# A change to a kernel

A Trainium2 kernel in raw Bass. Each change is traced through the code before it is run; then its result is given, and at the end why.

## The inputs

The reference program's inputs, by name, type and shape:

~~~text
x: float32 [12500, 64]
src: int32 [400000]
dst: int32 [400000]
edge_attr_32: float32 [400000, 32]
L0_gnn_W1: float32 [96, 64]
L0_gnn_b1: float32 [64]
L0_gnn_g1: float32 [64]
L0_gnn_be1: float32 [64]
L0_gnn_W2: float32 [64, 64]
L0_gnn_b2: float32 [64]
L0_gnn_Wu: float32 [128, 64]
L0_gnn_bu: float32 [64]
L0_gnn_gn: float32 [64]
L0_gnn_bn: float32 [64]
L1_gnn_W1: float32 [64, 256]
L1_gnn_b1: float32 [256]
L1_gnn_W2: float32 [256, 64]
L1_gnn_b2: float32 [64]
~~~

## The kernel

This version passes the check below. Parts that the changes do not touch are left out, as marked.

~~~python
import concourse.bass as bass
from concourse import mybir
from contextlib import ExitStack
def build_gnn(nc, x, src, dst, src_rows, dst_rows, dst_heads, head_cols, edge_pairs, edge_last, W1, b1, g1, be1, W2, b2, Wu, bu, gn, bn, M1, c1, M2, c2, out):
    f32, bf16, i32, i16 = mybir.dt.float32, mybir.dt.bfloat16, mybir.dt.int32, mybir.dt.int16
    ALU = mybir.AluOpType
    ACT = mybir.ActivationFunctionType
    X = mybir.AxisListType.X
    XY = mybir.AxisListType.XY
    EPS = 1e-5
    N, F = x.shape
    ED = edge_last.shape[1]
    BLOCKS, BC = src.shape[1], src.shape[2]
    EB = 128 * BC
    UN = 5
    ROUNDS = BLOCKS // UN
    WIN = 64
    WINDOWS = -(-N // WIN)
    H = M1.shape[1]
    HS = H // 128
    TP = max(t for t in range(1, 129) if N % t == 0)
    T = N // TP
    Q = 4
# ... lines 24 to 26 left out
    PAIRS = -(-BC // 2)
    E = BLOCKS * EB
    COLS = E // 128
    SLOTS = 64
    NT = -(-N // 128)
# ... lines 32 to 36 left out
    KC = COLS // 125
    KP = COLS // CHUNKS
    GP = 8
    GPS = 64 // GP
    GW = 128
# ... lines 42 to 45 left out
    with ctx:
        def sb(name, shape, dt=f32):
            return ctx.enter_context(nc.sbuf_tensor(name, shape, dt))
        def region(name, size):
            left = [sb(name, [128, size // 4]), 0]
            def view(shape, dt=f32):
                count = 1
                for n in shape[1:]:
                    count *= n
                words = (count * (2 if dt == bf16 else 4) + 3) // 4
                part = left[0][0:shape[0], left[1]:left[1] + words]
                left[1] += words
                assert left[1] <= size // 4, (name, left[1] * 4, size)
                if dt != f32:
                    part = part.bitcast(dt)[:, 0:count]
                if len(shape) > 2:
                    names = "abcd"[:len(shape) - 1]
                    part = part.rearrange(f"p ({' '.join(names)}) -> p {' '.join(names)}",
                                          **{k: n for k, n in zip(names[:-1], shape[1:-1])})
                return part
            def again(keep=0):
                left[1] = keep // 4
            return view, again
        def sem(name):
            return ctx.enter_context(nc.semaphore(name))
        ptab = nc.dram_tensor("layer0_rows", (N, F), f32, kind="Internal").ap()
# ... lines 72 to 75 left out
        src_all = sb("src_all", [128, BLOCKS, BC], i16)
        rel_all = sb("rel_all", [128, BLOCKS, BC], bf16)
        base_int = sb("base_int", [1, BLOCKS], i32)
# ... lines 79 to 104 left out
        ident = sb("ident", [128, 128])
        winf = sb("winf", [128, WIN], bf16)
# ... lines 107 to 111 left out
        gat = sb("gat", [128, UN, BC, F])
        oh = sb("oh", [128, UN, BC, WIN])
        st = sb("st", [128, UN, 3, BC])
        XB = T * F * 4
        UPD = XB + 5 * CH * F * 4 + 2 * Q * TP * 4
        SETUP = UPD + Q * F * 4
        CNT = 2 * GW * T * 2
        L1B = CNT + 3 * F * 4 + 2 * GP * (128 + 2 * T) * 2
        view, again = region("node_buffers", max(SETUP + 4 * (COLS + 1) + 2 * COLS + 2 + 3 * 4 * KP + 1024, XB + 3 * HS * Q * TP * 4,
# ... lines 121 to 128 left out
        again(XB + 3 * CH * F * 4 + 2 * Q * TP * 4)
        upd = view([TP, CH, F])
        rest = view([TP, CH, F])
        again(XB)
        iot = view([128, 128], i32)
        wint = view([128, WIN], i32)
# ... lines 135 to 140 stand in the diff
        cnt = view([128, 2, GW * T], bf16)
        raw = view([128, 3 * F])
        ohl = view([128, 2, GP // 2, 128, 2], bf16)
        ohk = view([128, 2, GP // 2, 2 * T, 2], bf16)
        keyl = view([128, TILES, 64], bf16)
        keyh = view([128, TILES, 64], bf16)
        again(UPD)
        slot_test = [view([128, 16, SLOTS], bf16) for _ in range(2)]
        again(SETUP)
# ... lines 150 to 156 left out
        again(SETUP)
        eq23 = [view([128, COLS], bf16) for _ in range(2)]
        again(SETUP)
        hol = view([125, 2, HQ // 2, 128, 2], bf16)
        hoh = view([125, 2, HQ // 2, NT, 2], bf16)
        view, again = region("edge_buffers", max(3 * F * T * 2, 38400))
        dst_all = view([128, BLOCKS, BC], i32)
        heads = view([128, BLOCKS, BC], i32)
        src_raw = view([128, BLOCKS, BC], i32)
        b2part = view([1, 3, F], bf16)
        b2left = view([1, 2, F])
        again(2 * COLS * 4)
# ... lines 169 to 171 left out
        key_cnt = view([125, HEAD * KC], bf16)
        key_lo = view([125, HEAD * KC], bf16)
        key_hi = view([125, HEAD * KC], bf16)
        tcol = view([128, 1])
        carry = view([NT, NT])
# ... lines 177 to 183 stand in the diff
        again()
# ... lines 185 to 190 stand in the diff
        xtab_t = xtab.rearrange("(t p) f -> p t f", p=TP)
        htab_t = htab.rearrange("(t p) f -> p t f", p=TP)
        def bcast(a, n):
            return a.unsqueeze(2).broadcast_to([a.shape[0], a.shape[1], n])
        def per_tile(a, n):
            return a.unsqueeze(1).broadcast_to([a.shape[0], n, a.shape[1]])
        NORM = 15
        def wait(eng, semaphore, value):
            if not isinstance(value, int) or value > 0:
                eng.wait_ge(semaphore, value)
        def repeated(eng, count, body, lead=1):
            for g in range(lead):
                body(g)
            with eng.Fori(lead, count) as g:
                body(g)
        turns = {}
        def wait_alone(eng, name):
            if name not in turns:
                turns[name] = sem(f"turns_of_{name}")
            eng.sem_inc(turns[name], 1)
        HALF = 6
        RSTD = 12
        def rstd_step(v, k, total, y, t):
            if k == 0:
                return v.tensor_scalar(total, total, 1.0 / F, EPS, ALU.mult, ALU.add)
            if k == 1:
                return v.tensor_scalar(t.bitcast(i32), total.bitcast(i32), 1, None, ALU.logical_shift_right)
            if k == 2:
                return v.tensor_scalar(y.bitcast(i32), t.bitcast(i32), -1.0, float(0x5F3759DF), ALU.mult, ALU.add)
# ... lines 220 to 223 left out
            return v.scalar_tensor_tensor(y, t, 1.5, y, ALU.add, ALU.mult)
        def rstd(v, total, y, t, step, base):
            for k in range(RSTD):
                if k:
                    v.wait_ge(step, base + k)
                rstd_step(v, k, total, y, t).then_inc(step, 1)
            v.wait_ge(step, base + RSTD)
# ... lines 231 to 276 left out
        with nc.Block() as block:
# ... lines 278 to 334 left out
            def _(pool):
                pool.iota(iot[:, :], [[1, 128]], base=0, channel_multiplier=-1).then_inc(s_iota, 1)
                pool.iota(wint[:, :], [[1, WIN]], base=0, channel_multiplier=0).then_inc(s_iota, 1)
# ... lines 338 to 374 left out
            def _(v):
# ... lines 376 to 451 left out
                def column_keys():
                    v.wait_ge(s_cnt, HEAD)
                    v.wait_ge(s_headk, 16)
                    v.tensor_copy(key_cnt[:, :], zp[1][0:125, 0:HEAD * KC]).then_inc(s_hk, 1)
                    for w in range(HEAD):
                        v.tensor_scalar(node[:, w, :], head_k[:, :], float(w), None, ALU.add).then_inc(s_hk, 1)
                    v.wait_ge(s_hk, 1 + HEAD)
                    v.tensor_scalar(node_hi[:, :, :], node[:, :, :], 1.0 / 128, -63.5 / 128, ALU.mult, ALU.add).then_inc(s_hk, 1)
                    v.wait_ge(s_hk, 2 + HEAD)
                    v.tensor_scalar(node_hi[:, :, :], node_hi[:, :, :], float(3 << 22), float(3 << 22),
                                    ALU.add, ALU.subtract).then_inc(s_hk, 1)
                    v.wait_ge(s_hk, 3 + HEAD)
                    v.scalar_tensor_tensor(key_lo[:, :].rearrange("p (w k) -> p w k", w=HEAD), node_hi[:, :, :], -128.0,
                                           node[:, :, :], ALU.mult, ALU.add).then_inc(s_hk, 1)
# ... lines 466 to 501 left out
                v.tensor_copy(deg[:, :], zp[0][:, 0:NT]).then_inc(s_deg, 1)
                v.wait_ge(s_deg, 1)
                v.tensor_reduce(worst[:, 4:5], deg[:, :], X, ALU.max).then_inc(s_test, 1)
                v.wait_ge(s_tot, 1)
                v.tensor_copy(tcol[0:NT, :], zp[1][0:NT, 0:1]).then_inc(s_deg, 1)
# ... lines 507 to 509 left out
                for k, least in ((1, HEAD), (3, WIN), (4, SLOTS + 1)):
                    v.tensor_scalar(worst[:, k:k + 1], worst[:, k:k + 1], 1.0 - least, None, ALU.add).then_inc(s_test, 1)
                v.wait_ge(s_test, 9)
                v.tensor_reduce(worst[:, 5:6], worst[:, 0:5], X, ALU.max).then_inc(s_test, 1)
                v.wait_ge(s_tot, 2)
                v.tensor_copy(off_i[:, :], ag[1][:, 0:NT]).then_inc(s_deg, 1)
                v.wait_ge(s_wt, 1)
                v.tensor_reduce(worst_row[:, :], ag[0][0:1, 0:128], X, ALU.max).then_inc(s_test, 1)
# ... lines 518 to 520 left out
                v.tensor_copy(gb[:, :, :], zp[0][:, 0:3 * F].rearrange("p (k f) -> p k f", k=3)).then_inc(s_dstep, 1)
            @block.scalar
            def _(a):
                def square(g):
                    wait(a, s_cen, 2 * g + 1)
                    a.activation(sqc[:, :, :], xc[:, :, :], ACT.Square).then_inc(s_sqd, 1)
# ... lines 527 to 530 left out
                def columns(g, q):
# ... lines 532 to 534 left out
                    a.activation(cols[:, q % 2, :], tp[q % 2][:, 0:Q * TP], ACT.Copy).then_inc(s_cp, 1)
                def table_rows(g, q):
                    wait(a, s_pr, BQ * g + q + 1)
                    wait(a, s_ps[q], 16 * g)
                    a.activation(prow[:, q * Q:(q + 1) * Q, :],
                                 mp[q % 2][0:TP, 0:Q * F].rearrange("p (t f) -> p t f", t=Q),
                                 ACT.Copy).then_inc(s_prc, 1)
                def step(g):
                    last = g - 1
                    for q in range(BQ):
                        if q == min(2, BQ - 1) and g < CHUNKS:
                            square(g)
                        if g > 0:
                            columns(last, q)
                            if q:
                                table_rows(last, q - 1)
                    if g > 0:
                        table_rows(last, BQ - 1)
                    if g < CHUNKS:
                        relu(g)
                    if g == 1:
                        a.wait_ge(s_srcl, 16)
                        a.activation(src_all[:, :, :], src_raw[:, :, :], ACT.Copy).then_inc(s_src, 1)
                a.wait_ge(s_const, 15)
                for g in range(CHUNKS + 1):
                    step(g)
            @block.tensor
            def _(pe):
# ... lines 563 to 565 left out
                def turn(g, q):
                    wait(pe, s_cp, BQ * g + max(q - 1, 0))
                    for t in range(Q):
                        mm = pe.transpose(tp[q % 2][:, t * TP:(t + 1) * TP], hpad[:, q * Q + t, :],
                                          ident[0:TP, 0:TP])
                    mm.then_inc(s_tr, 1)
                def column_counts(w):
                    pe.wait_ge(s_eq, w + 1)
                    for k in range(KC):
                        mm = pe.matmul(zp[1][0:125, w * KC + k:w * KC + k + 1], eqs[w % 4][:, k * 125:(k + 1) * 125],
                                       one_col[:, :], start=True, stop=True)
                    mm.then_inc(s_cnt, 1)
                def column_products(i):
                    last = HEAD * KC // HQ - 1
                    pe.wait_ge(s_hoh, 3 * i + 3)
                    for q in range(HQ):
                        mm = pe.matmul(zp[0][:, 0:NT], hol[:, i % 2, q // 2, :, q % 2], hoh[:, i % 2, q // 2, :, q % 2],
                                       start=(i == 0 and q == 0), stop=(i == last and q == HQ - 1))
                    mm.then_inc(s_hist, 1)
# ... lines 585 to 589 left out
                def chunk(g):
                    wait(pe, s_pad, g + 1)
                    turn(g, 0)
                    for q in range(BQ):
# ... lines 594 to 597 left out
                        pe.matmul(mp[q % 2][0:TP, 0:Q * F], ones[:, 0:TP], b1q[:, :, :].rearrange("o t f -> o (t f)"),
                                  start=True, stop=False)
                        for t in range(Q):
                            mm = pe.matmul(mp[q % 2][0:TP, t * F:(t + 1) * F], cols[F:2 * F, q % 2, t * TP:(t + 1) * TP],
                                           w1n[F:2 * F, :], start=False, stop=(t == Q - 1))
                        mm.then_inc(s_pr, 1)
# ... lines 604 to 611 left out
                pe.matmul(zp[1][0:NT, 0:1], deg[:, :], onesm[:, 0:1], start=True, stop=True).then_inc(s_tot, 1)
                pe.matmul(ag[1][:, 0:NT], tri[:, :], deg[:, :], start=True, stop=False)
                pe.matmul(zp[0][:, 0:3 * F], ones[:, :], rows[:, 2:5, :].rearrange("o k f -> o (k f)"),
                          start=True, stop=True).then_inc(s_bp, 1)
                pe.wait_ge(s_deg, 3)
                pe.matmul(ag[1][:, 0:NT], onesm[0:NT, :], carry[:, :], start=False, stop=True).then_inc(s_tot, 1)
                pe.wait_ge(s_test, 10)
                pe.transpose(ag[0][0:1, 0:128], worst[:, 5:6], ident[:, :]).then_inc(s_wt, 1)
        def gather(pool, table, n, j, done):
            for c in range(BC):
# ... lines 622 to 641 stand in the diff
                mm = pe.matmul(o[:, k * 128:(k + 1) * 128], hT[:, j, k * 128:(k + 1) * 128], w2d[:, :],
                               start=False, stop=(k == PAIRS - 1), skip_group_check=True)
            if BC % 2:
                k = BC // 2
# ... lines 646 to 654 stand in the diff
            return v.tensor_tensor(oh[:, j, :, :], per_tile(winf[:, :], BC), bcast(rel, WIN), ALU.is_equal)
        def block_of(t, n):
            return t[:, n, :] if isinstance(n, int) else t[:, bass.ds(n, 1), :].rearrange("p o c -> p (o c)")
        def load_edges(sp, n, j, done):
            def of(t):
                return t[n, :, :] if isinstance(n, int) else t[bass.ds(n, 1), :, :].rearrange("o k e -> (o k) e")
            sp.dma_start(ea[:, j, 0:(BC // 2) * 128], of(edge_pairs)).then_inc(done, 16)
# ... lines 662 to 686 stand in the diff
        g_ea = [sem(f"l0_edges_loaded{j}") for j in range(UN)]
        g_gat = [sem(f"rows_gathered{j}") for j in range(UN)]
        g_ep = sem("l0_edge_products")
        g_z = sem("l0_z_ready")
        g_sq = sem("l0_z_squared")
        g_red = sem("l0_squares_summed")
        g_ra = sem("l0_rstd_first_steps")
        g_rb = sem("l0_rstd_last_steps")
        g_n = sem("l0_z_normalised")
        g_t = sem("l0_z_transposed")
        g_h = sem("l0_hidden_ready")
        g_m = sem("l0_second_products")
        g_msg = sem("l0_messages_ready")
# ... lines 700 to 779 stand in the diff
                    if there(n):
                        wait(v, g_ra if k else g_red, n * HALF + k if k else n + 1)
                        rstd_step(v, k, st[:, s, 0, :], st[:, s, 1, :], st[:, s, 2, :]).then_inc(g_ra, 1)
                def last_step(k, s, n):
# ... lines 784 to 802 stand in the diff
                    if there(n3):
                        wait(v, g_sum, n3 + 1 - UN)
                        one_hot(v, s3, block_of(rel_all, n3)).then_inc(g_oh, 1)
                    last_step(2, s2, n2)
                    first_step(2, s1, n1)
# ... lines 808 to 831 stand in the diff
            x_done, x_idx, x_gat, x_rel = map(gsem, ("block_done", "index_ready", "rows_gathered", "window_steps"))
            x_oh, x_sum, x_add = map(gsem, ("one_hot_ready", "window_summed", "sums_added"))
            if layer == 0:
                x_ea, x_ep, x_z, x_sq, x_st = map(gsem, ("edges_loaded", "edge_products", "z_ready", "squared", "rstd_steps"))
                x_n, x_t, x_h, x_m, x_msg = map(gsem, ("normalised", "transposed", "hidden_ready", "second_products", "messages_ready"))
            x_dst = gsem("dst_loaded")
            def sync(sp):
                with sp.Fori(0, BLOCKS) as n:
                    sp.wait_ge(x_done, n + 1)
                    sp.dma_start(dst_n[:, :], block_of(dst, n)).then_inc(x_dst, 16)
                    if layer == 0:
                        load_edges(sp, n, 0, x_ea)
            def gpsimd(pool):
                with pool.Fori(0, BLOCKS) as n:
                    pool.wait_ge(x_idx, n + 1)
                    wait_alone(pool, "gpsimd")
                    gather(pool, table, n, 0, x_gat)
            def scalar(a):
                with a.Fori(0, BLOCKS) as n:
                    a.wait_ge(x_done, n + 1)
                    indices(a, n, 0).then_inc(x_idx, 1)
                    if layer == 0:
                        a.wait_ge(x_z, n + 1)
                        a.activation(sq[:, 0, :, :], gat[:, 0, :, :], ACT.Square).then_inc(x_sq, 1)
                        a.wait_ge(x_t, n + 1)
                        a.activation(hT[:, 0, :], tp[0][:, 0:PAIRS * 128], ACT.Silu,
                                     bias=gcol[:, 1:2], scale=gcol[:, 0:1]).then_inc(x_h, 1)
                        a.wait_ge(x_m, n + 1)
                        a.activation(msg[:, 0, :, :], mp[0][:, 0:BC * F].rearrange("p (c f) -> p c f", c=BC),
                                     ACT.Silu).then_inc(x_msg, 1)
            def tensor(pe):
                with pe.Fori(0, BLOCKS) as n:
                    if layer == 0:
                        pe.wait_ge(x_ea, 32 * n + 32)
                        pe.wait_ge(x_done, n + 1)
                        edge_products(pe, 0).then_inc(x_ep, 1)
# ... lines 868 to 870 left out
                        second_products(pe, 0).then_inc(x_m, 1)
                        pe.wait_ge(x_msg, n + 1)
                    else:
                        pe.wait_ge(x_gat, n * (16 * BC) + 16 * BC)
                    wait_alone(pe, "tensor")
                    with pe.Fori(0, WINDOWS) as w:
# ... lines 877 to 883 stand in the diff
                v.sem_inc(x_add, 1)
                with v.Fori(0, BLOCKS) as n:
                    v.wait_ge(x_dst, 16 * n + 16)
                    v.memset(wbase[:, :], 0.0).then_inc(x_rel, 1)
                    if layer == 0:
                        v.wait_ge(x_ep, n + 1)
                        v.wait_ge(x_gat, n * (16 * BC) + 16 * BC)
                        z = gat[:, 0, :, :]
                        v.tensor_tensor(z, zp[0][:, 0:BC * F].rearrange("p (c f) -> p c f", c=BC), z,
                                        ALU.add).then_inc(x_z, 1)
                        v.wait_ge(x_sq, n + 1)
                        v.tensor_reduce(st[:, 0, 0, :], sq[:, 0, :, :], X, ALU.add).then_inc(x_st, 1)
                        v.wait_ge(x_st, n * (RSTD + 1) + 1)
                        rstd(v, st[:, 0, 0, :], st[:, 0, 1, :], st[:, 0, 2, :], x_st, n * (RSTD + 1) + 1)
                        v.tensor_tensor(zn[:, 0, 0:BC, :], z, bcast(st[:, 0, 1, :], F), ALU.mult).then_inc(x_n, 1)
                    with v.Fori(0, WINDOWS) as w:
# ... lines 900 to 903 left out
                        v.wait_ge(x_sum, k + 1)
                        one_hot(v, 0, reln[:, :]).then_inc(x_oh, 1)
                        v.tensor_scalar(wbase[:, :], wbase[:, :], float(WIN), None, ALU.add).then_inc(x_rel, 1)
                        v.wait_ge(x_sum, k + 2)
                        v.wait_ge(x_add, k + 1)
                        to = cT[0:F, bass.ds(w * WIN, WIN)]
                        v.tensor_tensor(to, to, ag[0][0:F, 0:WIN], ALU.add).then_inc(x_add, 1)
# ... lines 911 to 934 left out
        general(0, ptab)
# ... lines 936 to 965 left out
        far = [t[:, :, :, :].rearrange("p j c f -> p (j c f)")[:, 1024:1024 + GB // 2 * BC] for t in (gat, oh)]
# ... lines 967 to 969 left out
        with nc.Block() as block:
# ... lines 971 to 1000 left out
            def _(pe):
                def update(g):
                    for q in range(BQ):
                        wait(pe, u_w, BQ * g + q + 1)
                        wait(pe, u_s, BQ * g + max(q - 1, 0))
                        for t in range(Q):
                            o = mp[q % 2][0:TP, t * F:(t + 1) * F]
                            pe.matmul(o, ones[:, 0:TP], rows[:, 1, :], start=True, stop=False)
                            mm = pe.matmul(o, cols[:, q % 2, t * TP:(t + 1) * TP], wu[:, :],
                                           start=False, stop=True)
                        mm.then_inc(u_u, 1)
                def turn_rows(g):
                    wait(pe, u_h, g + 1)
                    for q in range(BQ):
                        wait(pe, u_cp, BQ * g + max(q - 1, 0))
                        for t in range(Q):
                            mm = pe.transpose(tp[q % 2][0:F, t * TP:(t + 1) * TP], prow[:, q * Q + t, :],
                                              ident[0:TP, 0:TP])
                        mm.then_inc(u_t, 1)
                def turn_keys(c):
# ... lines 1021 to 1023 left out
                    for k in range(len(batches_of_tiles[c])):
                        for e, to in ((0, zp), (1, ag)):
                            for h in range(2):
                                mm = pe.matmul(to[k // 8][h * 64:(h + 1) * 64, k % 8 * 64:(k % 8 + 1) * 64],
                                               held(c)[:, k, :, e], identb[:, h:128:2], start=True, stop=True)
                    mm.then_inc(u_kt, 1)
                def step(g):
                    if g > 1:
                        turn_keys(g - 2)
                    update(g)
                    if g > 0:
                        turn_rows(g - 1)
# ... lines 1036 to 1041 left out
            def _(a):
                def silu(g):
                    for q in range(BQ):
                        wait(a, u_u, BQ * g + q + 1)
                        wait(a, u_c, 2 * g - 1)
                        a.activation(upd[:, q * Q:(q + 1) * Q, :],
                                     mp[q % 2][0:TP, 0:Q * F].rearrange("p (t f) -> p t f", t=Q),
                                     ACT.Silu).then_inc(u_s, 1)
                def square(g, k):
                    wait(a, u_c, 2 * g + k + 1)
                    a.activation(sqc[:, :, :], xc[:, :, :], ACT.Square).then_inc(u_q, 1)
# ... lines 1053 to 1077 left out
                def step(g):
                    if g > 0:
                        square(g - 1, 0)
                    silu(g)
                    if g > 1:
                        middle_part(g - 2)
                    if g > 0:
                        square(g - 1, 1)
                        table_rows(g - 1)
                    if g > 1:
                        copy_keys(g - 2)
# ... lines 1089 to 1098 left out
            def _(v):
                def mean_of(of, base):
                    v.tensor_reduce(stat[:, 0, :], of, X, ALU.add).then_inc(u_v, 1)
# ... lines 1102 to 1104 left out
                def scale(base, g, k):
                    v.wait_ge(u_q, 2 * g + k + 1)
                    v.tensor_reduce(stat[:, 2, :], sqc[:, :, :], X, ALU.add).then_inc(u_v, 1)
# ... lines 1108 to 1110 left out
                    v.tensor_tensor(xc[:, :, :], xc[:, :, :], bcast(stat[:, 3, :], F), ALU.mult).then_inc(u_v, 1)
# ... lines 1112 to 1116 left out
                def mask(c):
# ... lines 1118 to 1121 left out
                    v.tensor_tensor(test, iol[:, 0:SLOTS, 0].unsqueeze(1).broadcast_to([128, n, SLOTS]),
                                    bcast(deg[:, tiles], SLOTS), ALU.is_lt).then_inc(u_low1, 1)
# ... lines 1124 to 1126 left out
                def chunk(g):
# ... lines 1128 to 1132 left out
                    v.tensor_tensor(xc[:, :, :], upd[:, :, :], bcast(stat[:, 1, :], F), ALU.subtract).then_inc(u_c, 1)
# ... lines 1134 to 1140 left out
                    v.tensor_tensor(xc[:, :, :], xc[:, :, :], per_tile(gb[0:TP, 1, :], CH), ALU.add).then_inc(u_x, 1)
                    wait(v, u_x, 3 * g + 2)
                    v.tensor_tensor(xg, xg, xc[:, :, :], ALU.add).then_inc(u_x, 1)
                    wait(v, u_x, 3 * g + 3)
                    mean_of(xg, second)
                    v.tensor_tensor(xc[:, :, :], xg, bcast(stat[:, 1, :], F), ALU.subtract).then_inc(u_c, 1)
                    scale(second, g, 1)
                v.wait_ge(u_dst, 32)
                for k in range(2):
                    v.tensor_scalar(far[k], far[k].bitcast(i32), float(T0 * 128), float(WIN), ALU.is_ge, ALU.mult).then_inc(u_far, 1)
                for k in range(2):
                    rel = rel_all[:, k * (GB // 2):(k + 1) * (GB // 2), :]
                    v.wait_ge(u_far, k + 1)
                    v.tensor_tensor(rel, rel, far[k].rearrange("p (n c) -> p n c", c=BC), ALU.add).then_inc(u_far, 1)
# ... lines 1155 to 1173 left out
        L0_ROWS = ROUNDS * 16 * BC
        k_oh = sem("l1_one_hot_ready")
        k_sum = sem("l1_window_summed")
        k_add = sem("l1_sums_added")
# ... lines 1178 to 1185 left out
        built = [ps[:, 2 * k:2 * k + 2, 0:4 * T] for k in range(2)]
        wide = ps[:, 4, 0:3 * F]
        turned = ps[0:F, 5, 0:GW]
        agl = [ps[:, 6 + k, :] for k in range(2)]
# ... lines 1190 to 1196 left out
        def two(body):
# ... lines 1198 to 1201 left out
        def tiles(eng, body):
            repeated(eng, ITER - 1, two(body))
            two(body)(ITER - 1)
# ... lines 1205 to 1208 left out
        with nc.Block() as block:
            @block.gpsimd
            def _(pool):
                def step(r, j):
                    n = r * UN + j
                    wait(pool, k_idx, n + 1)
                    wait(pool, k_sum, n - UN + 1)
                    wait_alone(pool, "gpsimd")
                    gather(pool, htab, n, j, g_gat[j])
                def both(r):
                    for j in range(UN):
                        step(r, j)
# ... lines 1221 to 1223 left out
            def _(a):
                def index(r, j):
                    n = r * UN + j
                    wait(a, k_sum, n - UN + 1)
# ... lines 1228 to 1248 left out
                    raw_sums(TILES - 1)
            @block.tensor
            def _(pe):
                def sums(r, j):
                    n = r * UN + j
# ... lines 1254 to 1260 stand in the diff
                        wait(pe, d_raw, d)
                    for t in range(lo, hi):
                        mm = pe.matmul(wide, cnt[0:TP, s, t:t + (GW - 1) * T + 1:T],
                                       hparts[:, t, :, :].rearrange("p k f -> p (k f)"), start=(t == 0), stop=(t == T - 1))
                    if hi == T:
                        mm.then_inc(d_sum, 1)
                def turn(d):
                    wait(pe, d_raw, d + 1)
                    wait(pe, d_add, d)
                    for k in range(3):
                        mm = pe.matmul(turned, raw[:, k * F:(k + 1) * F], ident[:, :], start=(k == 0), stop=(k == 2))
                    mm.then_inc(d_turn, 1)
                def pairs(d, ch):
# ... lines 1274 to 1276 left out
                    for i in range(4):
                        k = (ch % 2) * 4 + i
                        mm = pe.matmul(built[ch % 2][:, i // 2, (i % 2) * 2 * T:(i % 2 + 1) * 2 * T],
                                       ohl[:, ch // 2 % 2, k // 2, :, k % 2], ohk[:, ch // 2 % 2, k // 2, :, k % 2],
                                       start=True, stop=True)
                    mm.then_inc(d_use, 1)
# ... lines 1283 to 1298 left out
            def _(v):
                def hots(r, j):
                    n = r * UN + j
                    wait(v, k_sum, n + 1 - UN)
                    one_hot(v, j, block_of(rel_all, n)).then_inc(k_oh, 1)
                def add_block(r, j, groups):
                    n = r * UN + j
# ... lines 1306 to 1312 stand in the diff
                    wait(v, d_add, d)
                    at = (T0 + d) * 128
                    to = cT[0:F, at:at + GW] if isinstance(d, int) else cT[0:F, bass.ds(at, GW)]
                    v.tensor_tensor(to, to, turned, ALU.add).then_inc(d_add, 1)
                def spread(keys, d, g, n):
# ... lines 1318 to 1356 left out
        hp = [[ps[:, HS * k + h, 0:Q * TP] for h in range(HS)] for k in range(HB)]
        op = [ps[0:TP, HS * HB + k, 0:Q * F] for k in range(2)]
# ... lines 1359 to 1364 left out
        with nc.Block() as block:
# ... lines 1366 to 1373 left out
            def _(pe):
                def second(q, b):
                    wait(pe, e_r, HS * b + HS)
                    wait(pe, e_x, b + 1 - slot_back(q, 2))
                    for t in range(Q):
                        for h in range(HS):
                            mm = pe.matmul(op[q % 2][:, t * F:(t + 1) * F], hid[:, q % HB, h, t * TP:(t + 1) * TP],
                                           m2[:, h, :], start=(h == 0), stop=(h == HS - 1))
                    mm.then_inc(e_o, 1)
# ... lines 1383 to 1403 left out
            def _(v):
                def chunk(g):
                    for q, b in batches(g):
                        xb = xs[:, bass.ds(b * Q, Q), :]
                        wait(v, e_ld[q], g * 16 + 16)
                        v.tensor_tensor(xb, xb, per_tile(gb[0:TP, 2, :], Q), ALU.add).then_inc(e_c, 1)
                        wait(v, e_c, b + 1)
                        wait(v, e_o, b + 1)
                        v.tensor_tensor(xb, xb, op[q % 2].rearrange("p (t f) -> p t f", t=Q), ALU.add).then_inc(e_x, 1)
# ... lines 1413 to 1421 left out
BLOCK_COLUMNS = 5
INPUTS = ["x", "src", "dst", "src_rows", "dst_rows", "dst_heads", "head_cols", "edge_pairs", "edge_last", "L0_gnn_W1", "L0_gnn_b1", "L0_gnn_g1", "L0_gnn_be1", "L0_gnn_W2", "L0_gnn_b2",
          "L0_gnn_Wu", "L0_gnn_bu", "L0_gnn_gn", "L0_gnn_bn", "L1_gnn_W1", "L1_gnn_b1", "L1_gnn_W2", "L1_gnn_b2"]
def kernel(x, src, dst, edge_attr_32, **weights):
# ... lines 1426 to 1429 left out
    edges = 128 * BLOCK_COLUMNS
# ... lines 1431 to 1455 left out
~~~

## The check

Each version is built for the chip and then run in the instruction-level simulator with its race detector on. The run must end, and the outputs must be finite and agree with the reference within bounds. A version can fail by a data race, a semaphore race, a deadlock, NaN or inf, wrong values, a read of memory that it has not written, or a refusal by the build. The simulator fills memory that was never written with NaN and refuses most reads of bytes that still belong to an earlier tile.

## Change 1, to the kernel above

~~~diff
--- before.py
+++ after.py
@@ -135,6 +135,8 @@
         iol_i = view([128, 256], i32)
         ioh_i = view([128, 4 * T], i32)
         again(XB)
+        zn = view([128, UN, 2 * PAIRS, F])
+        again(XB)
         HB = 3
         hid = view([128, HB, HS, Q * TP])
         again()
@@ -177,7 +179,6 @@
         again()
         ea = view([2 * ED, UN, PAIRS * 128])
         zb = view([128, UN, BC, F])
-        zn = view([128, 2, 2 * PAIRS, F])
         sq = view([128, 2, BC, F])
         hT = view([128, UN, PAIRS * 128])
         msg = view([128, UN, BC, F])
@@ -185,6 +186,8 @@
         hparts = view([TP, T, 3, F], bf16)
         ps = ctx.enter_context(nc.psum_tensor("ps", [128, 8, 512], f32))
         zp, tp, mp, ag = ([ps[:, 2 * k + i, :] for i in range(2)] for k in range(4))
+        zp3 = [ps[:, k, :] for k in (0, 1, 7)]
+        ag5 = [ps[:, 6, k * WIN:(k + 1) * WIN] for k in range(UN)]
         x_t = x.rearrange("(t p) f -> p t f", p=TP)
         out_t = out.rearrange("(t p) f -> p t f", p=TP)
         ptab_t = ptab.rearrange("(t p) f -> p t f", p=TP)
@@ -622,20 +625,22 @@
                 pool.indirect_dma_start(
                     out=gat[:, j, c, :], out_offset=None, in_=table[:, :],
                     in_offset=bass.IndirectOffsetOnAxis(ap=idx[:, j, c:c + 1], axis=0)).then_inc(done, 16)
-        def edge_products(pe, j):
+        def edge_products(pe, j, o=None):
+            o = zp[0] if o is None else o
             for k in range(PAIRS):
                 two = 2 * k + 1 < BC
-                mm = pe.matmul(zp[j % 2][:, 2 * k * F:(2 * k + 1 + two) * F],
+                mm = pe.matmul(o[:, 2 * k * F:(2 * k + 1 + two) * F],
                                ea[0:(1 + two) * ED, j, k * 128:(k + 1) * 128],
                                w1e[0:(1 + two) * ED, 0:(1 + two) * F], start=True, stop=True)
             return mm
-        def transposes(pe, j):
+        def transposes(pe, j, o=None):
+            o = tp[0] if o is None else o
             for k in range(PAIRS):
-                mm = pe.transpose(tp[j % 2][:, k * 128:(k + 1) * 128],
-                                  zn[:, j % 2, 2 * k:2 * k + 2, :].rearrange("p c f -> p (c f)"), ident[:, :])
+                mm = pe.transpose(o[:, k * 128:(k + 1) * 128],
+                                  zn[:, j, 2 * k:2 * k + 2, :].rearrange("p c f -> p (c f)"), ident[:, :])
             return mm
-        def second_products(pe, j):
-            o = mp[j % 2]
+        def second_products(pe, j, o=None):
+            o = mp[0] if o is None else o
             pe.matmul(o[:, 0:BC * F], ones_b[:, :], b2rep[:, :, :].rearrange("o c f -> o (c f)"),
                       start=True, stop=False, skip_group_check=True)
             for k in range(BC // 2):
@@ -646,9 +651,9 @@
                 mm = pe.matmul(o[:, k * 128:k * 128 + F], hT[0:F, j, k * 128:(k + 1) * 128],
                                w2d[0:F, 0:F], start=False, stop=True, skip_group_check=True)
             return mm
-        def window_sums(pe, j, rows_of, to=ag):
+        def window_sums(pe, j, rows_of, to):
             for c in range(BC):
-                mm = pe.matmul(to[j % 2][0:F, 0:WIN], rows_of[:, c, :], oh[:, j, c, :],
+                mm = pe.matmul(to[0:F, 0:WIN], rows_of[:, c, :], oh[:, j, c, :],
                                start=(c == 0), stop=(c == BC - 1))
             return mm
         def one_hot(v, j, rel):
@@ -662,25 +667,34 @@
             sp.dma_start(ea[0:ED, j, (BC // 2) * 128:], of(edge_last)).then_inc(done, 16)
         def indices(a, n, j):
             return a.activation(idx[:, j, :], block_of(src_all, n), ACT.Copy)
-        def add_sums(v, n, j, of=ag):
+        def add_sums(v, n, of):
             b = v.value_load(base_int[0:1, bass.ds(n, 1)], min_val=0, max_val=N)
             to = cT[0:F, bass.ds(b, WIN)]
-            return v.tensor_tensor(to, to, of[j % 2][0:F, 0:WIN], ALU.add)
+            return v.tensor_tensor(to, to, of[0:F, 0:WIN], ALU.add)
         def before(j):
             return 1 if j == 0 else 2
-        def lagged(r, j, lag):
-            r2, j2 = r + (j - lag) // UN, (j - lag) % UN
-            return r2, j2, r2 * UN + j2
+        DB = 2 * UN
+        def lagged(e, j, lag):
+            return (j - lag) % UN, e * DB + j - lag
+        def rows_before(e, j):
+            return 2 * e + j // UN
+        Z_BANK = [0, 1, 2, 0, 1, 2, 0, 1, 2, 1]
+        def z_bank(j):
+            return zp3[Z_BANK[j % DB]]
+        def z_back(j):
+            return next(k for k in range(1, DB) if Z_BANK[(j - k) % DB] == Z_BANK[j % DB])
         def there(n):
             return not isinstance(n, int) or 0 <= n < BLOCKS
-        def rounds(eng, step, lag, lead=1):
-            for j in range(lead * UN):
-                step(j // UN, j % UN)
-            with eng.Fori(lead, ROUNDS - 1) as r:
-                for j in range(UN):
-                    step(r, j)
-            for j in range(UN + lag):
-                step(ROUNDS - 1, j)
+        def rounds(eng, step, lag, lead=2):
+            whole = BLOCKS // DB
+            for e in range(lead):
+                for j in range(DB):
+                    step(e, j)
+            with eng.Fori(lead, whole) as e:
+                for j in range(DB):
+                    step(e, j)
+            for j in range(BLOCKS - whole * DB + lag):
+                step(whole, j)
         def flagged(eng):
             return eng.value_load(flag[0:1, 0:1], min_val=0, max_val=1)
         g_idx = sem("l0_index_ready")
@@ -700,80 +714,87 @@
         g_oh = sem("l0_one_hot_ready")
         g_sum = sem("l0_window_summed")
         g_add = sem("l0_sums_added")
+        RED, RSTD1, RSTD2, TURN, HID, SECOND, MSG, HOT, WSUM, WADD = 1, 2, 3, 5, 6, 7, 8, 8, 10, 12
+        EARLY = 2
         with nc.Block() as block:
             @block.sync
             def _(sp):
-                def step(r, j):
-                    n = r * UN + j
-                    wait(sp, g_ep, n - UN + 1)
-                    load_edges(sp, n, j, g_ea[j])
+                def step(e, j):
+                    s, n = lagged(e, j, 0)
+                    if there(n):
+                        wait(sp, g_ep, n - UN + 1)
+                        load_edges(sp, n, s, g_ea[s])
                 with sp.If(flagged(sp) == 0):
-                    rounds(sp, step, 0)
+                    rounds(sp, step, 0, lead=1)
             @block.gpsimd
             def _(pool):
-                def step(r, j):
-                    n = r * UN + j
-                    wait(pool, g_idx, n + 1)
-                    wait(pool, g_z, n - UN + 1)
-                    wait_alone(pool, "gpsimd")
-                    gather(pool, ptab, n, j, g_gat[j])
+                def step(e, j):
+                    s, n = lagged(e, j, 0)
+                    if there(n):
+                        wait(pool, g_idx, n + 1)
+                        wait(pool, g_z, n - UN + 1)
+                        wait_alone(pool, "gpsimd")
+                        gather(pool, ptab, n, s, g_gat[s])
                 with pool.If(flagged(pool) == 0):
-                    rounds(pool, step, 0)
+                    rounds(pool, step, 0, lead=1)
             @block.tensor
             def _(pe):
-                def step(r, j):
-                    _, s, n = lagged(r, j, 3)
+                def edges(e, j):
+                    s, n = lagged(e, j, 0)
+                    if there(n):
+                        wait(pe, g_ea[s], rows_before(e, j) * 32 + 32)
+                        wait(pe, g_z, n + 1 - z_back(j))
+                        edge_products(pe, s, z_bank(j)).then_inc(g_ep, 1)
+                def step(e, j):
+                    s, n = lagged(e, j, TURN)
                     if there(n):
                         wait(pe, g_n, n + 1)
-                        wait(pe, g_h, n + 1 - before(s))
-                        transposes(pe, s).then_inc(g_t, 1)
-                    _, s, n = lagged(r, j, 4)
+                        wait(pe, g_h, n + 1 - 2)
+                        transposes(pe, s, tp[(j - TURN) % 2]).then_inc(g_t, 1)
+                    s, n = lagged(e, j, SECOND)
                     if there(n):
                         wait(pe, g_h, n + 1)
-                        wait(pe, g_msg, n + 1 - before(s))
-                        second_products(pe, s).then_inc(g_m, 1)
-                    q, s, n = lagged(r, j, -1)
-                    if there(n):
-                        wait(pe, g_ea[s], q * 32 + 32)
-                        wait(pe, g_z, n + 1 - before(s))
-                        edge_products(pe, s).then_inc(g_ep, 1)
-                    _, s, n = lagged(r, j, 5)
+                        wait(pe, g_msg, n + 1 - 2)
+                        second_products(pe, s, mp[(j - SECOND) % 2]).then_inc(g_m, 1)
+                    edges(e, j + EARLY)
+                    s, n = lagged(e, j, WSUM)
                     if there(n):
                         wait(pe, g_msg, n + 1)
                         wait(pe, g_oh, n + 1)
-                        wait(pe, g_add, n + 1 - before(s))
-                        window_sums(pe, s, msg[:, s, :, :]).then_inc(g_sum, 1)
+                        wait(pe, g_add, n + 1 - UN)
+                        window_sums(pe, s, msg[:, s, :, :], ag5[s]).then_inc(g_sum, 1)
                 pe.wait_ge(s_zero, 1)
                 with pe.If(flagged(pe) == 0):
-                    pe.wait_ge(g_ea[0], 32)
-                    edge_products(pe, 0).then_inc(g_ep, 1)
-                    rounds(pe, step, 5, lead=2)
+                    for j in range(EARLY):
+                        edges(0, j)
+                    rounds(pe, step, WSUM)
             @block.scalar
             def _(a):
-                def step(r, j):
-                    _, s, n = lagged(r, j, 0)
+                def step(e, j):
+                    s, n = lagged(e, j, 0)
                     if there(n):
                         wait(a, g_z, n + 1)
-                        wait(a, g_red, n + 1 - before(s))
-                        a.activation(sq[:, s % 2, :, :], zb[:, s, :, :], ACT.Square).then_inc(g_sq, 1)
+                        wait(a, g_red, n + 1 - 2)
+                        a.activation(sq[:, j % 2, :, :], zb[:, s, :, :], ACT.Square).then_inc(g_sq, 1)
                         if there(n + UN):
                             indices(a, n + UN, s).then_inc(g_idx, 1)
-                    _, s, n = lagged(r, j, 3)
+                    s, n = lagged(e, j, HID)
                     if there(n):
                         wait(a, g_t, n + 1)
                         wait(a, g_m, n + 1 - UN)
-                        a.activation(hT[:, s, :], tp[s % 2][:, 0:PAIRS * 128], ACT.Silu,
+                        a.activation(hT[:, s, :], tp[(j - HID) % 2][:, 0:PAIRS * 128], ACT.Silu,
                                      bias=gcol[:, 1:2], scale=gcol[:, 0:1]).then_inc(g_h, 1)
-                    _, s, n = lagged(r, j, 4)
+                    s, n = lagged(e, j, MSG)
                     if there(n):
                         wait(a, g_m, n + 1)
                         wait(a, g_sum, n + 1 - UN)
-                        a.activation(msg[:, s, :, :], mp[s % 2][:, 0:BC * F].rearrange("p (c f) -> p c f", c=BC),
+                        a.activation(msg[:, s, :, :],
+                                     mp[(j - MSG) % 2][:, 0:BC * F].rearrange("p (c f) -> p c f", c=BC),
                                      ACT.Silu).then_inc(g_msg, 1)
                 with a.If(flagged(a) == 0):
                     for j in range(UN):
                         indices(a, j, j).then_inc(g_idx, 1)
-                    rounds(a, step, 4, lead=2)
+                    rounds(a, step, MSG)
             @block.vector
             def _(v):
                 def first_step(k, s, n):
@@ -784,19 +805,20 @@
                     if there(n):
                         wait(v, g_rb if k else g_ra, n * HALF + (k if k else HALF))
                         rstd_step(v, HALF + k, st[:, s, 0, :], st[:, s, 1, :], st[:, s, 2, :]).then_inc(g_rb, 1)
-                def step(r, j):
-                    q, s, n = lagged(r, j, 0)
-                    _, s1, n1 = lagged(r, j, 1)
-                    _, s2, n2 = lagged(r, j, 2)
-                    _, s3, n3 = lagged(r, j, 3)
-                    _, s6, n6 = lagged(r, j, 6)
+                def step(e, j):
+                    s, n = lagged(e, j, 0)
+                    sr, nr = lagged(e, j, RED)
+                    s1, n1 = lagged(e, j, RSTD1)
+                    s2, n2 = lagged(e, j, RSTD2)
+                    s3, n3 = lagged(e, j, HOT)
+                    s6, n6 = lagged(e, j, WADD)
                     last_step(0, s2, n2)
                     first_step(0, s1, n1)
                     if there(n):
                         wait(v, g_ep, n + 1)
-                        wait(v, g_gat[s], q * (16 * BC) + 16 * BC)
+                        wait(v, g_gat[s], rows_before(e, j) * (16 * BC) + 16 * BC)
                         wait(v, g_n, n + 1 - UN)
-                        v.tensor_tensor(zb[:, s, :, :], zp[s % 2][:, 0:BC * F].rearrange("p (c f) -> p c f", c=BC),
+                        v.tensor_tensor(zb[:, s, :, :], z_bank(j)[:, 0:BC * F].rearrange("p (c f) -> p c f", c=BC),
                                         gat[:, s, :, :], ALU.add).then_inc(g_z, 1)
                     last_step(1, s2, n2)
                     first_step(1, s1, n1)
@@ -808,24 +830,24 @@
                     if there(n6):
                         wait(v, g_sum, n6 + 1)
                         wait(v, g_add, n6)
-                        add_sums(v, n6, s6).then_inc(g_add, 1)
+                        add_sums(v, n6, ag5[s6]).then_inc(g_add, 1)
                     last_step(3, s2, n2)
                     first_step(3, s1, n1)
-                    if there(n):
-                        wait(v, g_sq, n + 1)
-                        v.tensor_reduce(st[:, s, 0, :], sq[:, s % 2, :, :], X, ALU.add).then_inc(g_red, 1)
+                    if there(nr):
+                        wait(v, g_sq, nr + 1)
+                        v.tensor_reduce(st[:, sr, 0, :], sq[:, (j - RED) % 2, :, :], X, ALU.add).then_inc(g_red, 1)
                     for k in range(4, HALF):
                         last_step(k, s2, n2)
                         first_step(k, s1, n1)
                     if there(n2):
                         wait(v, g_rb, n2 * HALF + HALF)
-                        wait(v, g_t, n2 + 1 - before(s2))
-                        v.tensor_tensor(zn[:, s2 % 2, 0:BC, :], zb[:, s2, :, :], bcast(st[:, s2, 1, :], F),
+                        wait(v, g_t, n2 + 1 - UN)
+                        v.tensor_tensor(zn[:, s2, 0:BC, :], zb[:, s2, :, :], bcast(st[:, s2, 1, :], F),
                                         ALU.mult).then_inc(g_n, 1)
                 v.memset(zn[:, :, :, :], 0.0).then_inc(s_zero, 1)
                 v.wait_ge(s_zero, 1)
                 with v.If(flagged(v) == 0):
-                    rounds(v, step, 6, lead=2)
+                    rounds(v, step, WADD)
         def general(layer, table):
             def gsem(name):
                 return sem(f"general{layer}_{name}")
@@ -877,7 +899,7 @@
                         k = n * WINDOWS + w
                         pe.wait_ge(x_oh, k + 1)
                         pe.wait_ge(x_add, k + 1)
-                        window_sums(pe, 0, msg[:, 0, :, :] if layer == 0 else gat[:, 0, :, :]).then_inc(x_sum, 1)
+                        window_sums(pe, 0, msg[:, 0, :, :] if layer == 0 else gat[:, 0, :, :], ag[0]).then_inc(x_sum, 1)
             def vector(v):
                 v.sem_inc(x_done, 1)
                 v.sem_inc(x_sum, 1)
@@ -1254,7 +1276,7 @@
                     wait(pe, g_gat[j], r * (16 * BC) + L0_ROWS + 16 * BC)
                     wait(pe, k_oh, n + 1)
                     wait(pe, k_add, n + 1 - before(j))
-                    window_sums(pe, j, gat[:, j, :, :], agl).then_inc(k_sum, 1)
+                    window_sums(pe, j, gat[:, j, :, :], agl[j % 2]).then_inc(k_sum, 1)
                 def product(d, s, lo, hi):
                     if lo == 0:
                         wait(pe, d_copy, (d + 1) * CHS)
@@ -1306,7 +1328,7 @@
                     wait(v, k_sum, n + 1)
                     wait(v, k_add, n)
                     wait(v, d_add, groups)
-                    add_sums(v, n, j, agl).then_inc(k_add, 1)
+                    add_sums(v, n, agl[j % 2]).then_inc(k_add, 1)
                 def add_tile(d, blocks):
                     wait(v, d_turn, d + 1)
                     wait(v, k_add, blocks)
~~~

### Trace

1. Hunks in order.
 - `zn` moves from `edge_buffers`, two slots, to `node_buffers` at XB, UN=5 slots.
 - `zp3` names PSUM banks 0, 1, 7. `ag5` names five 64-column pieces of bank 6.
 - `edge_products`, `transposes`, `second_products`, `window_sums` and `add_sums` take their PSUM operand as an argument.
 - `lagged` and `rounds` count in `DB` = 10 blocks. `Z_BANK`, `z_bank`, `z_back` and `rows_before` are new.
 - Layer 0's tensor, scalar and vector engines get new lags: RED 1, RSTD1 2, RSTD2 3, TURN 5, HID 6, SECOND 7, MSG 8, HOT 8, WSUM 10, WADD 12, EARLY 2.
 - The general path passes `ag[0]`; layer 1 passes `agl[j % 2]`.

2. `zn`: 5·6·64·4 = 7680 bytes per partition if F=64, starting at XB. The setup views there (`iot`, `wint`) belong to the earlier block. `v.memset(zn[:, :, :, :], 0.0).then_inc(s_zero, 1)` covers all slots, the unused sixth column included, and the tensor engine waits for `s_zero`. The update views come in a later block. Whether an omitted view at XB must survive cannot be seen. `edge_buffers` only shrinks.

3. `zn` reuse. Block 7 writes slot 2 after `g_t >= 7+1-5 = 3`, so block 2's transpose is complete. `transposes` reads `zn[:, j, ...]` with the same s. In the loop the slot is (j-lag)%5 and 10e is a multiple of 5, so slots stay n%5. Ordered.

4. z banks. `Z_BANK` gives blocks 0..9 the banks 0,1,7,0,1,7,0,1,7,1, then block 10 takes bank 0. `z_back`: j=0 finds j=6, so 4; j=1 finds 9, so 2; j=2 finds 8, so 4; j=3 to 8 give 3; j=9 finds 7, so 2. Block 11 waits for g_z ≥ 10, which is the completed read of block 9. Block 19 waits for g_z ≥ 18, the read of block 17. `edges(e, j + EARLY)` reaches j=11, and both helpers reduce it mod 10. Does bank 7 have another user in this block? `ag5` is wholly in bank 6, so it does not.

5. Load and gather counts. Block 17 is e=1, j=7, slot 2: `rows_before` = 3, since blocks 2, 7 and 12 came earlier. The gather wait is therefore 4·16·BC and the edge wait is 4·32. For the early call with e=1, j=11, the block is 21, slot 1, and 4 earlier loads give 160. Correct.

6. Loop ends. Fori runs e to whole-1, and there `there(n)` is always true for an expression. The last PE trip asks for blocks up to 10·whole+1, and the last scalar trip indexes up to 10·whole+4. With BLOCKS ≡ 5 mod 10 both exist; with BLOCKS ≡ 0 mod 10 the PE would wait for loads never issued. BLOCKS is not printed. The size 38400 gives a hint: three int32 views of COLS=3125 take 37500, and with 384 and 512 the sum is 38396, so BLOCKS=625, remainder 5. That fits, but it is an inference. In that case the tails run 5+lag steps from block 620 and drain everything.

7. Double-buffered banks. The transpose of n writes tp[n%2] after g_h ≥ n-1, so block n-2 has been read; HID reads `tp[(j - HID) % 2]`, again n%2 since DB is even. `mp` works the same through g_msg ≥ n-1. `sq` uses n%2, with g_red ≥ n-1 before the overwrite. All ordered.

8. Deadlock? Vector step t needs edges t, issued in PE step t-2. PE step t first needs g_n for t-5 (vector step t-2) and g_h for t-7 (scalar step t-1). The scalar engine at step t-1 needs g_z for t-1, whose edges came in PE step t-3, and g_t for t-7, from PE step t-2. Sum n, in PE step n+10, needs msg from scalar step n+8 and the one-hot from vector step n+8. The reduction in vector step t needs the square in scalar step t-1. Each of these leads back to an earlier PE step; the priming edges 0 and 1 start the chain.

9. rstd. The reduction of n is in vector step n+1, first steps in n+2, last steps in n+3, each under `g_red`, `g_ra` or `g_rb`. Slot `st[:, s]` is refilled by block n+5 in step n+6. No overlap.

10. Window sums. PE writes `ag5[s]`, bank 6, partitions 0..F-1, behind `wait(pe, g_add, n + 1 - UN)`. Vector reads `ag5[s6]`, the same bank and partitions, behind `wait(v, g_sum, n6 + 1)`. Bytes first: block n+5 overwrites columns s·64 only once add n is complete, so bytes do not clash. `start=True` clears bits across the bank but not data, and each five-matmul group is finished before the next starts, so values survive.

11. Bank next. Take block 20 in PE step 30. Its sum waits for g_add ≥ 16, so adds through block 15 are complete. May add 18 be running then? It needs g_sum ≥ 19, reached in PE step 28. It sits in vector step 30, whose z add needs edges 30, also issued in PE step 28. Do PE step 30's other waits order it? Transposes of 25 need g_n ≥ 26, vector step 28. Edges 32 use z bank 1 (j=12, so 2), `z_back` 4, so g_z ≥ 29, vector step 28. The g_oh ≥ 21 wait is also vector step 28. None covers the adds of steps 29 or 30, blocks 17 and 18. Nor does the vector engine wait for sum 20 before adding 18 or 19. So a PE write and a vector read of bank 6, quadrants 0 and 1, have no order.

12. Does disjointness of columns rescue it? The Trainium skill's PSUM page says that two engines on one bank and quadrant at once raise PSUM_COLLISION even with disjoint columns, and that the guard must be by bank, not by address. The old code alternated banks 6 and 7 with `g_add >= n+1-before(s)`; the new wait is by slot within one bank.

13. General path and layer 1: `ag[0]` is the old `ag[0]` for j=0. `agl[j % 2]` equals the old `to[j % 2]` and keeps `before(j)`. Unchanged.

14. Weighing: data slots, counts, step order and the z banks hold. The step that fails is 11, the unordered accesses of bank 6 by PE and vector, recurring through steady state. Second is the possible loop overrun in step 6, unlikely by the size inference. The remaining doubt is whether the detector compares by bank or only by bytes. Forecast: a PSUM bank conflict between `window_sums` and `add_sums` is reported.

Verdict before the run: it fails with a data race (chance of passing: 36 in 100).

### Result

The version failed with a data race.

~~~text
PsumBankConflict: PSUM bank conflict (core 0): DVE READ(ps) and the earlier PE WRITE(ps) both use PSUM bank 6, partitions 0-31, and nothing orders them: the earlier instruction is PE instruction #738 and engine DVE is only synchronized with PE instructions through #708.
Prior Instruction I-2486 :  PE Matmult out=[dt.float32@ps_set+3200:[[4096, 64], [1, 64]]] in=[dt.float32@oh_set+896:[[1600, 128], [1, 64]], dt.float32@edge_buffers_set+6976:[[9600, 128], [1, 64]]] start_tensor_calc=False stop_tensor_calc=True tile_size=(128, 64) tile_position=(0, 0)  update:S[l0_window_summed]++1
Current Instruction I-4058 : DVE TensorTensor out=[dt.float32@cT_set:R[DVE_tmp_4061][[12628, 64], [1, 64]]] in=[dt.float32@cT_set:R[DVE_tmp_4061][[12628, 64], [1, 64]], dt.float32@ps_set+3072:[[4096, 64], [1, 64]]] op=AluOpType.add  update:S[l0_sums_added]++1
~~~

## Trying a fix

Step 11 found it: the DVE add reads `ps` at 3072, piece 0 of bank 6, while PE #738 writes piece 2 at 3200, two blocks later; DVE knows PE only through #708. Sharing one bank, sum n must wait for every earlier add: `g_add` at least n.

~~~diff
--- before.py
+++ after.py
@@ -762,5 +762,5 @@
                         wait(pe, g_msg, n + 1)
                         wait(pe, g_oh, n + 1)
-                        wait(pe, g_add, n + 1 - UN)
+                        wait(pe, g_add, n)
                         window_sums(pe, s, msg[:, s, :, :], ag5[s]).then_inc(g_sum, 1)
                 pe.wait_ge(s_zero, 1)
~~~

Sum n now follows add n-1, and add n follows sum n through `g_sum`, so bank 6 alternates strictly. The new risk is a deadlock: PE step n+10 waits for vector step n+11, whose z add needs edges n+11. Those are issued in PE step n+9, and its one-hot needs only sum n-2, so no cycle closes. The other bank guards traced clean; a hidden overlap of `zn` at XB remains possible. Chance of passing: 86 in 100.

The patched version passed the check.

The run confirms that bank 6 was the fault and that the new wait brings no deadlock; the patched version was not run on a chip. The patch cures the fault: with one bank, sum n and add n-1 have to be ordered, and the new wait puts the add first. It keeps the z banks, the lags and `zn`, but gives up any overlap of a sum with an earlier add, so the five pieces of `ag5` allow no sums ahead.

## Why change 1 failed

The rule that decides the case is the Trainium skill's PSUM rule: guard by bank and quadrant, not by address. Before the change, sums used bank 6 or 7 by `j % 2` (slot 4 and the next slot 0 both used bank 6), and `before(s)` ordered each write after the last add that read its bank. A chip would be harmed too if the accesses overlap in time, since that page reports error 1004 and mostly wrong data for the colliding reader (not run here).

The trace in hindsight. Step 11 decided it, with step 12 supplying the bank rule. One detail of step 11 is false: "Edges 32 use z bank 1". The call in PE step 30 is `edges(3, 0 + EARLY)`, so j is 2, `Z_BANK[2]` is 2 and `zp3[2]` is PSUM bank 7; its `g_z ≥ 29` is right. The trace followed block 20, but the conflict is already possible in the unrolled first steps, where `n + 1 - UN` is not positive.

The doubt in step 14, bank or bytes, is settled: the columns differ and the checker objects. Step 6's remainder of 5 rested on the buffer size and an unprinted `BLOCKS`. The patched version keeps `rounds` and still runs edge products ahead, so its pass supports that remainder. Step 2 left unseen views at XB open, and the patched version passed with `zn` there. It also keeps the three z banks of step 4.

To carry over. When several PSUM slots are packed into one bank to deepen a pipeline, check that each access is ordered against other engines' reads and writes of every slot in that bank and quadrant, not only of its own columns.
